# A change to a kernel

A Trainium2 kernel in raw Bass. Each change is traced through the code before it is run; then its result is given, and at the end why.

## The inputs

From the reference program:

~~~python
kernel_name = 'mk_seq_postln_d1_jaxref_r8_e00cc0'
~~~

The reference program's inputs, by name, type and shape:

~~~text
L0_attn_hidden_states: float32 [16, 256, 128]
L0_attn_in_w_cls: float32 [384, 128]
L0_attn_in_b_cls: float32 [384]
L0_attn_out_w_cls: float32 [128, 128]
L0_attn_out_b_cls: float32 [128]
L0_attn_in_w_loc: float32 [384, 128]
L0_attn_in_b_loc: float32 [384]
L0_attn_out_w_loc: float32 [128, 128]
L0_attn_out_b_loc: float32 [128]
L0_ffn_gate_w: float32 [64, 128]
L0_ffn_gate_bias: float32 [64]
L0_ffn_We_gate: float32 [64, 128, 64]
L0_ffn_We_up: float32 [64, 128, 64]
L0_ffn_We_down: float32 [64, 64, 128]
L0_ffn_Ws_gate: float32 [128, 64]
L0_ffn_Ws_up: float32 [128, 64]
L0_ffn_Ws_down: float32 [64, 128]
~~~

## The kernel

This version passes the check below. Parts that the changes do not touch are left out, as marked.

~~~python
import numpy as np
import concourse.bass as bass
from concourse import mybir
from contextlib import ExitStack
P = 128
BATCH, SEQ, E = 16, 256, 128
HEADS, DH, WIN = 16, 8, 16
NG, GH = 4, 4
TOK = BATCH * SEQ
NT = SEQ // P
QT = P - 2 * WIN
QN = [QT, QT, SEQ - 2 * QT]
NW = len(QN)
XW = QT * (NW - 1) + P
EXP, F, TOPK, NGRP, TOPG = 64, 64, 8, 8, 4
GS = EXP // NGRP
NPAIR = EXP // 2 + 1
QUARTERS = 4
QTOK = TOK // QUARTERS
SUB = 512
NSUB = QTOK // SUB
NEG = -1e30
EPS = 1e-5
ROUTE_SCALE = 2.5
SM_SCALE = 1.0 / float(np.sqrt(DH))
C_ID = 0
C_MQ = C_ID + P
C_MT = C_MQ + NW * P
C_SELM = C_MT + NW * QT
C_HEAD = C_SELM + NG * P
C_J = C_HEAD + HEADS
C_TOK = C_J + EXP + 2
C_C = C_TOK + NT * P
C_N = C_C + 3
B_QK, B_V, B_O, B_N = 0, 8 * P, 9 * P, 10 * P
W_QK = 0
W_V = W_QK + 8 * P
W_O, W_OC, W_QC, W_KC, W_VC = (W_V + P * n for n in range(1, 6))
W_G = W_VC + P
W_BQC, W_BKC, W_BVC = W_G + EXP, W_G + EXP + 1, W_G + EXP + 2
W_N = W_BVC + 1
def build(nc, x, wsmall, brows, gbias, wexp, consts, out):
    f32, f32r, bf16 = mybir.dt.float32, mybir.dt.float32r, mybir.dt.bfloat16
    ALU, ACT, AX = mybir.AluOpType, mybir.ActivationFunctionType, mybir.AxisListType
    ctx = ExitStack()
    with ctx:
        def sb(name, shape, dt=f32):
            return ctx.enter_context(nc.sbuf_tensor(name, shape, dt))
        def sem(name):
            return ctx.enter_context(nc.semaphore(name))
        def hold(eng):
            eng.sem_inc(holds, 1)
# ... lines 53 to 77 left out
        QB = sb("QB", [P, 2, NG, SEQ], f32r)
        KP = sb("KP", [P, 2, NG, XW], f32r)
        V = sb("V", [P, 2, NW, HEADS, 32])
# ... lines 81 to 126 left out
        wl = sb("wl", [P, 3, 3, P], f32r)
        wsel = sb("wsel", [P, 3, 2, F], f32r)
        SG, SU, H = (V[:].rearrange("p i w h c -> p (i w h c)")[:, NSUB * SUB * n:NSUB * SUB * (n + 1)]
                     .rearrange("p (s n) -> p s n", s=NSUB) for n in range(3))
        hh = sb("hh", [P, 3, NSUB, SUB], f32r)
        hl = sb("hl", [P, 3, NSUB, SUB], f32r)
        YT = sb("YT", [P, NSUB, SUB])
# ... lines 134 to 136 left out
        ymv = sb("ymv", [P, 4, 2])
        yve = sb("yve", [P, 4])
        yrs = sb("yrs", [P, 4])
        yo = sb("yo", [P, NSUB, 4, E])
        bank = [ctx.enter_context(nc.psum_tensor(f"bank{n}", [P, 512], f32)) for n in range(8)]
        bkF, bkB = bank[0], bank[1]
        S_bk, ST_bk = bank[2:4], bank[4:6]
        bkT, bkC = bank[6], bank[7]
        bkTb = bkT[:].bitcast(bf16)
        G_bk, U_bk, W_bk, Y_bk = bank[0:2], bank[2:4], bank[4:6], bank[6:8]
        ld_c, ld_x, ld_r, cst_ok, pool_c = sem("ld_c"), sem("ld_x"), sem("ld_r"), sem("cst_ok"), sem("pool_c")
        xfree = sem("xfree")
        xT_ps, xT_sb = sem("xT_ps"), sem("xT_sb")
        qk_ps, qk_hi, qk_sb = sem("qk_ps"), sem("qk_hi"), sem("qk_sb")
        v_ps, v_sb = sem("v_ps"), sem("v_sb")
        cu_s, cr_s = sem("cu_s"), sem("cr_s")
        s_ps, smax, m_ps, m_sb = sem("s_ps"), sem("smax"), sem("m_ps"), sem("m_sb")
        st_ps, expd, pv_ps, cn, cT_ps = sem("st_ps"), sem("expd"), sem("pv_ps"), sem("cn"), sem("cT_ps")
        b_ps = sem("b_ps")
# ... lines 156 to 158 left out
        o_ps, dveq, var_s, pw_s, x1_s = sem("o_ps"), sem("dveq"), sem("var_s"), sem("pw_s"), sem("x1_s")
        x1T_ps, x1T_sb, g_ps, th_s, wc_s, w_ps, wT_s = (sem(n) for n in (
            "x1T_ps", "x1T_sb", "g_ps", "th_s", "wc_s", "w_ps", "wT_s"))
        x1c_s, x1l_s = sem("x1c_s"), sem("x1l_s")
        holds = sem("holds")
        yq = sem("yq")
        ld_w, wh_s, wl_s, wsel_s = sem("ld_w"), sem("wh_s"), sem("wl_s"), sem("wsel_s")
        g_ps2, u_ps, w_b, sg_s, su_s, h_s, hh_s, hl_s, y_ps = (sem(n) for n in (
            "g_ps2", "u_ps", "w_b", "sg_s", "su_s", "h_s", "hh_s", "hl_s", "y_ps"))
        yT_s, yt_ps, yrr, yvar, ypw, yo_s, st_o = (sem(n) for n in (
            "yT_s", "yt_ps", "yrr", "yvar", "ypw", "yo_s", "st_o"))
        block = ctx.enter_context(nc.Block())
        NQ = 4
        NS = NW * GH
        TRIOS = NPAIR // 3
        ATQ, BKQ = 10, 17
        @block.sync
        def _(sp):
            sp.dma_start(cst[:], consts).then_inc(ld_c, 16)
            sp.dma_start(wts[:], wsmall).then_inc(ld_c, 16)
            sp.dma_start(brow[:], brows).then_inc(ld_c, 16)
            sp.dma_start(gb[:], gbias.partition_broadcast(P)).then_inc(ld_c, 16)
            xv = x.rearrange("(b t p) e -> b p t e", t=NT, p=P)
            def load_x(b, u):
                sp.dma_start(xin[:, u], xv[b]).then_inc(ld_x, 16)
            def load_residual(b):
                sp.wait_ge(xfree, b + 1)
                hold(sp)
                sp.dma_start(xres[:], xv[b]).then_inc(ld_r, 16)
            load_x(0, 0)
            sp.wait_ge(ld_x, 16)
            load_x(1, 1)
            load_residual(0)
            with sp.Fori(0, BATCH // 2 - 1) as i:
                for u in range(2):
                    sp.wait_ge(clsV, 14 * i + 7 * u + 6)
                    hold(sp)
                    load_x(2 * i + 2 + u, u)
                    load_residual(2 * i + 1 + u)
            load_residual(BATCH - 1)
            def load(j, n, pair):
                sp.wait_ge(wl_s, n)
                hold(sp)
                sp.wait_ge(ld_w, 16 * n)
                hold(sp)
                sp.dma_start(wraw[:, (j + 1) % 3], wexp[pair]).then_inc(ld_w, 16)
            ov = out.rearrange("(q t p) e -> q p t e", t=SUB // P, p=P)
            sp.dma_start(wraw[:, 0], wexp[0]).then_inc(ld_w, 16)
            def store(q, s):
                i = NSUB * q + s - NSUB
                sp.wait_ge(yo_s, i + 1)
                hold(sp)
                sp.wait_ge(st_o, 16 * i + 32)
                hold(sp)
                sp.dma_start(ov[i], yo[:, s]).then_inc(st_o, 16)
            def load_trio(q, k, stores):
                for j in range(3):
                    load(j, q * NPAIR + 3 * k + j + 1, 3 * k + j + 1)
                    if stores and j < NSUB:
                        store(q, j)
            with sp.Fori(0, TRIOS) as k:
                load_trio(0, k, False)
            with sp.Fori(1, QUARTERS) as q:
                load_trio(q, 0, False)
                load_trio(q, 1, True)
                with sp.Fori(2, TRIOS) as k:
                    load_trio(q, k, False)
            for s in range(NSUB):
                store(QUARTERS, s)
            sp.wait_ge(st_o, 16 * QUARTERS * NSUB + 32)
        @block.gpsimd
        def _(pool):
# ... lines 231 to 234 left out
            pool.memset(negmb[:], 0.0).then_inc(pool_c, 1)
            pool.memset(gtop[:], 3e38).then_inc(pool_c, 1)
            pool.memset(ctxT[:], 0.0).then_inc(pool_c, 1)
            pool.memset(cpad[:], 0.0).then_inc(pool_c, 1)
            pool.memset(neg_half[:], -0.5).then_inc(pool_c, 1)
            pool.sem_inc(x1c_s, 1)
            pool.wait_ge(pool_c, 9)
            pool.memset(V[:, :, :, :, DH:DH + 1], 1.0).then_inc(pool_c, 1)
            pool.wait_ge(pool_c, 10)
            with pool.Fori(0, BATCH) as b:
                pool.wait_ge(var_s, b + 1)
                pool.tensor_tensor(rstd[:], veps[:], neg_half[:, 0:NT], ALU.pow).then_inc(pw_s, 1)
                pool.wait_ge(x1_s, b + 1)
                pool.tensor_copy(x1_all[:, bass.ds(NT * b, NT), :], x1t[:]).then_inc(x1c_s, 1)
                pool.wait_ge(x1T_sb, 2 * b + 2)
                pool.tensor_tensor(x1Tl[:, bass.ds(SEQ * b, SEQ)], x1Tf[:],
                                   x1Th[:, bass.ds(SEQ * b, SEQ)].bitcast(f32),
                                   ALU.subtract).then_inc(x1l_s, 1)
                pool.wait_ge(wr_s, b + 1)
                pool.tensor_tensor(wn[:], wun[:], wrec[:].unsqueeze(2).broadcast_to((P, NT, EXP)),
                                   ALU.mult).then_inc(poolq, 1)
                pool.wait_ge(poolq, 3 * b + 1)
                hold(pool)
                pool.tensor_scalar(wn[:], wn[:], ROUTE_SCALE, None, ALU.mult).then_inc(poolq, 1)
                pool.wait_ge(poolq, 3 * b + 2)
                hold(pool)
                pool.tensor_copy(wcat[:, :, 0], wn[:]).then_inc(poolq, 1)
                pool.wait_ge(poolq, 3 * b + 3)
                pool.tensor_tensor(wcat[:, :, 1], wn[:], wcat[:, :, 0].bitcast(f32), ALU.subtract).then_inc(wc_s, 1)
            def low_part(j, n):
                pool.wait_ge(wh_s, n + 1)
                pool.tensor_tensor(wl[:, j], wraw[:, j], wh[:, j].bitcast(f32), ALU.subtract).then_inc(wl_s, 1)
            def low_hidden(j, s, n):
                pool.wait_ge(hh_s, NSUB * n + s + 1)
                pool.tensor_tensor(hl[:, j, s], H[:, s], hh[:, j, s].bitcast(f32),
                                   ALU.subtract).then_inc(hl_s, 1)
            pool.sem_inc(wl_s, 2)
            pool.sem_inc(hl_s, 2)
            low_part(0, 0)
            def trio(q, k, tail, start=False):
                for j in range(3):
                    n = q * NPAIR + 3 * k + j
                    if not (start and j == 0):
                        low_hidden((j + 2) % 3, 1, n - 1)
                    low_part((j + 1) % 3, n + 1)
                    low_hidden(j, 0, n)
                    if tail and j > 0:
                        inverse_out(q, j - 1)
            def inverse_out(q, s):
                pool.wait_ge(yvar, NSUB * q + s - NSUB + 1)
                pool.tensor_tensor(yrs[:], yve[:], neg_half[:], ALU.pow).then_inc(ypw, 1)
            trio(0, 0, False, True)
            with pool.Fori(1, TRIOS) as k:
                trio(0, k, False)
            with pool.Fori(1, QUARTERS) as q:
                trio(q, 0, True)
                with pool.Fori(1, TRIOS) as k:
                    trio(q, k, False)
            low_hidden(2, 1, QUARTERS * NPAIR - 1)
            for s in range(NSUB):
                inverse_out(QUARTERS, s)
        @block.scalar
        def _(act):
# ... lines 298 to 303 left out
            act.activation(brow_h[:], brow[:], ACT.Copy).then_inc(cst_ok, 1)
            act.preload_act_table(ACT.Exp)
            act.sem_inc(expd, 2)
            act.sem_inc(cu_s, 1)
            act.sem_inc(cr_s, 1)
            act.sem_inc(th_s, 1)
            act.sem_inc(wT_s, 1)
            act.sem_inc(v_sb, 1)
            def x_rows(b, u):
                act.wait_ge(xT_ps, b + 1)
                act.activation(xT[:, u, WIN:WIN + SEQ], bkF[:, 0:SEQ], ACT.Copy).then_inc(xT_sb, 1)
            def high(b, k):
                act.wait_ge(qk_ps, NQ * b + k + 1)
                act.activation(hi4[:], bkF[:], ACT.Copy).then_inc(qk_hi, 1)
            def values(b, u):
                act.wait_ge(v_ps, b + 1)
                act.activation(V[:, u, :, :, 0:DH],
                               bkF[:, 0:NW * P].rearrange("p (w h d) -> p w h d", w=NW, h=HEADS),
                               ACT.Copy).then_inc(v_sb, 1)
            def max_row(b, t):
                act.wait_ge(m_ps, NW * b + t + 1)
                act.activation(negmT[:, 0:QN[t]], bkTb[:, 0:QN[t]], ACT.Copy).then_inc(m_sb, 1)
            def exps(b, t, groups=range(GH)):
                for r in groups:
                    act.wait_ge(st_ps, NS * b + GH * t + r + 1)
                    act.activation(Pe[:, r, :, 0:QN[t]],
                                   ST_bk[r % 2][:, 0:NG * QN[t]].rearrange("p (g q) -> p g q", g=NG),
                                   ACT.Exp, scale=SM_SCALE).then_inc(expd, 1)
            def context(b, t):
                act.wait_ge(pv_ps, NW * b + t + 1)
                act.activation(cu[:, 0:NG * QN[t]], bkC[:, 0:NG * QN[t]], ACT.Copy).then_inc(cu_s, 1)
            def ctx_rows(b, t):
                act.wait_ge(cT_ps, NW * b + t + 1)
                lo = 1 if t == 0 else 0
                act.activation(ctxT[:, QT * t + lo:QT * t + QN[t]], bkT[:, lo:QN[t]],
                               ACT.Copy).then_inc(cr_s, 1)
            def x1_rows(b):
                act.wait_ge(x1T_ps, b + 1)
                act.activation(x1Tf[:], bkB[:, 0:SEQ], ACT.Copy).then_inc(x1T_sb, 1)
                act.activation(x1Th[:, bass.ds(SEQ * b, SEQ)], bkB[:, 0:SEQ], ACT.Copy).then_inc(x1T_sb, 1)
            def gate_tanh(b):
                act.wait_ge(g_ps, b + 1)
                act.activation(th[:].rearrange("p j e -> p (j e)"), bkB[:, 0:NT * EXP], ACT.Tanh,
                               scale=0.5).then_inc(th_s, 1)
            def route_rows(b):
                act.wait_ge(w_ps, b + 1)
                act.activation(wT_all[:, bass.ds(SEQ * b, SEQ)], bkB[:, 0:SEQ], ACT.Copy).then_inc(wT_s, 1)
            def batch(b, u, back, front):
                max_row(b, 0)
                if front:
                    x_rows(b + 1, 1 - u)
                exps(b, 0, range(0, 2))
                if front:
                    high(b + 1, 0)
                exps(b, 0, range(2, GH))
                max_row(b, 1)
                if back:
                    x1_rows(b - 1)
                    gate_tanh(b - 1)
                act.wait_ge(clsP, 6 * b + 1)
                act.activation(cq[:], bkB[:, 0:1], ACT.Identity, bias=wts[:, W_BQC:W_BQC + 1]).then_inc(clsA, 1)
                context(b, 0)
                exps(b, 1)
                act.wait_ge(clsV, 7 * b + 3)
                act.activation(ca[:], bkB[0:HEADS, 0:SEQ], ACT.Exp, bias=cmax[:, 1:2], scale=SM_SCALE,
                               accum_out=csum[:, 0:1]).then_inc(clsA, 1)
                if front:
                    high(b + 1, 1)
                context(b, 1)
                ctx_rows(b, 0)
                max_row(b, 2)
                if front:
                    high(b + 1, 2)
                exps(b, 2, range(0, 2))
                if front:
                    high(b + 1, 3)
                exps(b, 2, range(2, GH))
                ctx_rows(b, 1)
                if front:
                    values(b + 1, 1 - u)
                context(b, 2)
                ctx_rows(b, 2)
                if back:
                    route_rows(b - 1)
            x_rows(0, 0)
            for k in range(NQ):
                high(0, k)
            values(0, 0)
            batch(0, 0, False, True)
            with act.Fori(0, BATCH // 2 - 1) as i:
                batch(2 * i + 1, 1, True, True)
                batch(2 * i + 2, 0, True, True)
            batch(BATCH - 1, 1, True, False)
            x1_rows(BATCH - 1)
            gate_tanh(BATCH - 1)
            route_rows(BATCH - 1)
            act.preload_act_table(ACT.Silu)
            act.sem_inc(sg_s, 2)
            act.sem_inc(yT_s, 2)
            def high_part(j, n):
                act.wait_ge(ld_w, 16 * n + 16)
                act.wait_ge(y_ps, NSUB * n + 1)
                act.activation(wh[:, j], wraw[:, j], ACT.Copy).then_inc(wh_s, 1)
            def hidden(s, n):
                act.wait_ge(g_ps2, NSUB * n + s + 1)
                act.wait_ge(su_s, NSUB * n + s + 1)
                act.activation(SG[:, s], G_bk[s][:], ACT.Silu).then_inc(sg_s, 1)
            def high_hidden(j, s, n):
                act.wait_ge(h_s, NSUB * n + s + 3)
                act.activation(hh[:, j, s], H[:, s], ACT.Copy).then_inc(hh_s, 1)
            high_part(0, 0)
            def out_rows(q, s):
                act.wait_ge(y_ps, NSUB * q * NPAIR + s + 4)
                act.activation(YT[:, s], Y_bk[s][:], ACT.Copy).then_inc(yT_s, 1)
            def trio(q, k, tail, start=False):
                for j in range(3):
                    n = q * NPAIR + 3 * k + j
                    hidden(0, n)
                    if tail and j == 0:
                        out_rows(q, 0)
                    if not (start and j == 0):
                        high_hidden((j + 2) % 3, 1, n - 1)
                    high_part((j + 1) % 3, n + 1)
                    hidden(1, n)
                    if tail and j == 0:
                        out_rows(q, 1)
                    high_hidden(j, 0, n)
            trio(0, 0, False, True)
            with act.Fori(1, TRIOS) as k:
                trio(0, k, False)
            with act.Fori(1, QUARTERS) as q:
                trio(q, 0, True)
                with act.Fori(1, TRIOS) as k:
                    trio(q, k, False)
            high_hidden(2, 1, QUARTERS * NPAIR - 1)
            for s in range(NSUB):
                out_rows(QUARTERS, s)
        @block.vector
        def _(dve):
            links = {}
            def link(ins, base, chain):
                links[chain] += 1
                ins.then_inc(chain, 1)
                dve.wait_ge(chain, base + links[chain])
            dve.wait_ge(cst_ok, 6)
            dve.scalar_tensor_tensor(brow_r[:], brow_h[:].bitcast(f32), c_b[0:4], brow[:],
                                     ALU.mult, ALU.add).then_inc(cst_ok, 1)
            dve.wait_ge(pool_c, 10)
            dve.sem_inc(smax, 2)
            dve.sem_inc(cn, 1)
            dve.sem_inc(xfree, 1)
            def rows_of(b, k, u):
                dve.wait_ge(qk_hi, NQ * b + k + 1)
                g = 2 * (k % 2)
                dst, c = (QB[:, u, g:g + 2, :], c_q) if k < 2 else (KP[:, u, g:g + 2, WIN:WIN + SEQ], c_k)
                dve.scalar_tensor_tensor(dst, hi4[:].bitcast(f32).rearrange("p (a s) -> p a s", a=2), c,
                                         bkF[:].rearrange("p (a s) -> p a s", a=2),
                                         ALU.mult, ALU.add).then_inc(qk_sb, 1)
            def maxima(b, t, groups=range(GH)):
                n = QN[t]
# ... lines 464 to 473 left out
            def normalise(b, t):
                n = QN[t]
                cv = bkT[0:n, :].rearrange("p (g r c) -> p g r c", g=NG, r=GH)
                dve.wait_ge(b_ps, NW * b + t + 1)
                link(dve.reciprocal(rec[0:n], cv[:, :, :, DH]), ATQ * b, dveq)
                dve.tensor_tensor(ctxn[0:n], cv[:, :, :, 0:DH],
                                  rec[0:n].unsqueeze(3).broadcast_to((n, NG, GH, DH)), ALU.mult).then_inc(cn, 1)
            def residual(b):
                base = BKQ * b
                dve.wait_ge(o_ps, b + 1)
                dve.wait_ge(ld_r, 16 * b + 16)
                dve.tensor_tensor(rr[:].rearrange("p j e -> p (j e)"), bkB[:, 0:NT * E],
                                  xres[:].rearrange("p j e -> p (j e)"), ALU.add).then_inc(xfree, 1)
                dve.wait_ge(xfree, b + 2)
                for j in range(NT):
                    last = dve.bn_stats(st6[:, j], rr[:, j])
                link(last, base, backq)
                hold(dve)
                for j in range(NT):
                    last = dve.bn_aggr(mv[:, j], st6[:, j])
                link(last, base, backq)
                dve.tensor_scalar(veps[:], mv[:, :, 1], EPS, None, ALU.add).then_inc(var_s, 1)
            def norm1(b):
                dve.wait_ge(pw_s, b + 1)
                dve.wait_ge(x1c_s, b + 1)
                for j in range(NT):
                    last = dve.tensor_scalar(x1t[:, j], rr[:, j], mv[:, j, 0:1], rstd[:, j:j + 1],
                                             ALU.subtract, ALU.mult)
                last.then_inc(x1_s, 1)
            def group_sums(b):
                base = BKQ * b
                dve.wait_ge(th_s, b + 2)
# ... lines 506 to 512 left out
                link(dve.tensor_tensor(gs[:], g8[:, :, :, 0], g8[:, :, :, 1], ALU.add), base, backq)
            def keep_groups(b):
                base = BKQ * b
                hold(dve)
# ... lines 517 to 525 left out
                link(dve.scalar_tensor_tensor(msk[:].rearrange("p j (a s) -> p j a s", a=NGRP),
                                              gout[:].unsqueeze(3).broadcast_to((P, NT, NGRP, GS)), NEG,
                                              sc[:].rearrange("p j (a s) -> p j a s", a=NGRP),
                                              ALU.mult, ALU.add), base, backq)
            def top_experts(b):
                base = BKQ * b
                hold(dve)
# ... lines 533 to 540 left out
                link(dve.tensor_tensor(wun[:], sg[:], sel[:], ALU.mult), base, backq)
            def inverse_sums(b):
                base = BKQ * b
                link(dve.reduce_sum(wsum[:], wun[:], AX.X), base, backq)
                link(dve.tensor_scalar(wsum[:], wsum[:], 1e-20, None, ALU.add), base, backq)
                dve.reciprocal(wrec[:], wsum[:]).then_inc(wr_s, 1)
            def cls_max(b):
                dve.wait_ge(clsP, 6 * b + 3)
                link(dve.tensor_reduce(cmax[:, 0:1], bkB[0:HEADS, 0:SEQ], AX.X, ALU.max, negate=True), ATQ * b, dveq)
                dve.tensor_scalar(cmax[:, 1:2], cmax[:, 0:1], SM_SCALE, None, ALU.mult).then_inc(clsV, 1)
            def cls_probs(b):
                dve.wait_ge(clsA, 2 * b + 2)
                link(dve.reciprocal(csum[:, 1:2], csum[:, 0:1]), ATQ * b, dveq)
                dve.tensor_scalar(ca[:], ca[:], csum[:, 1:2], None, ALU.mult).then_inc(clsV, 1)
            def cls_ctx(b):
                dve.wait_ge(clsP, 6 * b + 6)
                link(dve.tensor_tensor(cmm[:], bkB[:, 0:HEADS], head_mask, ALU.mult), ATQ * b, dveq)
                link(dve.reduce_sum(cctx[:], cmm[:], AX.X), ATQ * b, dveq)
                dve.tensor_tensor(cpad[:, 0:1], cctx[:], wts[:, W_BVC:W_BVC + 1], ALU.add).then_inc(clsV, 1)
            def cls_copy(b, k, dst, cols):
                dve.wait_ge(clsP, 6 * b + k)
                dve.tensor_copy(dst, bkB[:, 0:cols]).then_inc(clsV, 1)
            def batch(b, u, back, front):
                links[dveq] = links[backq] = 0
                maxima(b, 0, range(2, GH))
                maxima(b, 1)
                if back:
                    residual(b - 1)
                    norm1(b - 1)
                if front:
                    rows_of(b + 1, 0, 1 - u)
                maxima(b, 2)
                dve.wait_ge(clsA, 2 * b + 1)
                dve.tensor_scalar(qblk[:], head_mask, cq[:, 0:1], None, ALU.mult).then_inc(clsV, 1)
                if back:
                    group_sums(b - 1)
                cls_copy(b, 2, cqt[:], HEADS)
                normalise(b, 0)
                cls_max(b)
                cls_probs(b)
                if front:
                    rows_of(b + 1, 1, 1 - u)
                if back:
                    keep_groups(b - 1)
                cls_copy(b, 4, cat[:].rearrange("p j h -> p (j h)"), NT * HEADS)
                if front:
                    rows_of(b + 1, 2, 1 - u)
                cls_copy(b, 5, cxb[:], HEADS)
                normalise(b, 1)
                if back:
                    top_experts(b - 1)
                if front:
                    rows_of(b + 1, 3, 1 - u)
                if back:
                    inverse_sums(b - 1)
                cls_ctx(b)
                if front:
                    maxima(b + 1, 0, range(0, 2))
                normalise(b, 2)
                assert links[dveq] == ATQ and links[backq] in (0, BKQ), links
            for k in range(NQ):
                rows_of(0, k, 0)
            maxima(0, 0, range(0, 2))
            batch(0, 0, False, True)
            with dve.Fori(0, BATCH // 2 - 1) as i:
                batch(2 * i + 1, 1, True, True)
                batch(2 * i + 2, 0, True, True)
            batch(BATCH - 1, 1, True, False)
            links[backq] = 0
            for part in (residual, norm1, group_sums, keep_groups, top_experts, inverse_sums):
                part(BATCH - 1)
            dve.wait_ge(x1c_s, BATCH + 1)
            dve.sem_inc(su_s, 2)
            dve.sem_inc(h_s, 2)
            dve.sem_inc(yrr, 2)
            dve.sem_inc(st_o, 32)
            def hidden(s, n, routed):
                c = NSUB * n + s
                dve.wait_ge(sg_s, c + 3)
                dve.wait_ge(u_ps, c + 1)
                dve.tensor_tensor(SU[:, s], SG[:, s], U_bk[s][:], ALU.mult).then_inc(su_s, 1)
                dve.wait_ge(su_s, c + 3)
                dve.wait_ge(hl_s, c + 1)
                if routed is None:
                    dve.tensor_copy(H[:, s], SU[:, s]).then_inc(h_s, 1)
                else:
                    dve.wait_ge(w_b, routed + s + 1)
                    dve.tensor_tensor(H[:, s], SU[:, s], W_bk[s][:], ALU.mult).then_inc(h_s, 1)
            YL = 2
            def select(j, pair):
                dve.tensor_copy(wsel[:, (j + 1) % 3], jsel[:, bass.ds(2 * pair, 2)].unsqueeze(2)
                                .broadcast_to((P, 2, F))).then_inc(wsel_s, 1)
            def add_x1(q, s):
                i = NSUB * q + s - NSUB
                dve.wait_ge(yt_ps, i + 1)
                dve.tensor_tensor(yr[:, s], W_bk[s][:].rearrange("p (t e) -> p t e", e=E),
                                  x1_all[:, bass.ds((SUB // P) * i, SUB // P), :], ALU.add).then_inc(yrr, 1)
            def statistics(q, s):
# ... lines 639 to 649 left out
            def finish(q, s):
                i = NSUB * q + s - NSUB
                dve.wait_ge(ypw, i + 1)
                dve.wait_ge(st_o, 16 * i + 16)
                for t in range(SUB // P):
                    last = dve.tensor_scalar(yo[:, s, t], yr[:, s, t], ymv[:, t, 0:1], yrs[:, t:t + 1],
                                             ALU.subtract, ALU.mult)
                last.then_inc(yo_s, 1)
                dve.wait_ge(yo_s, i + 1)
                hold(dve)
            def quarter(q, tail):
                for s in range(NSUB):
                    hidden(s, q * NPAIR, None)
                    if s == 0:
                        select(0, 0)
                if tail:
                    for s in range(NSUB):
                        add_x1(q, s)
                for j in (1, 2):
                    for s in range(NSUB):
                        hidden(s, q * NPAIR + j, q * NSUB * (NPAIR - 1) + NSUB * (j - 1))
                        if s == 0:
                            select(j, j)
                        if tail:
                            (statistics, finish)[s](q, j - 1)
                with dve.Fori(1, TRIOS) as k:
                    for j in range(3):
                        for s in range(NSUB):
                            hidden(s, q * NPAIR + 3 * k + j,
                                   q * NSUB * (NPAIR - 1) + NSUB * 3 * (k - 1) + NSUB * (j + 2))
                            if s == 0:
                                select(j, 3 * k + j)
            quarter(0, False)
            with dve.Fori(1, QUARTERS) as q:
                quarter(q, True)
            for s in range(NSUB):
                add_x1(QUARTERS, s)
            for s in range(NSUB):
                statistics(QUARTERS, s)
                finish(QUARTERS, s)
        @block.tensor
        def _(pe):
            def mm(o, a, b_, first, last):
                return pe.matmul(o, a, b_, start=first, stop=last)
            pe.wait_ge(cst_ok, 7)
            pe.wait_ge(pool_c, 10)
            def x_rows(b, u):
                pe.wait_ge(ld_x, 16 * b + 16)
                pe.wait_ge(v_sb, b + 1)
                for j in range(NT):
                    last = pe.transpose(bkF[:, P * j:P * (j + 1)], xin[:, u, j], ident)
                last.then_inc(xT_ps, 1)
            def project(b, u, k):
                if k == 0:
                    pe.wait_ge(xT_sb, b + 1)
                else:
                    pe.wait_ge(qk_sb, NQ * b + k)
                for m in range(2):
# ... lines 708 to 712 left out
            def values(b, u):
                pe.wait_ge(qk_sb, NQ * b + NQ)
                for t in range(NW):
                    o = bkF[:, P * t:P * (t + 1)]
                    mm(o, ones_r[:, 0:P], brow_r[0:2, B_V:B_V + P], True, False)
                    last = mm(o, xT[:, u, QT * t:QT * t + P], wts[:, W_V:W_V + P], False, True)
                last.then_inc(v_ps, 1)
# ... lines 720 to 732 left out
            def max_rows(b, t):
                n = QN[t]
                pe.wait_ge(mb_s, NW * b + t + 1)
                if t != 1:
                    pe.wait_ge(cr_s, NW * b + (1 if t == 0 else 2))
                hold(pe)
                pe.transpose(bkTb[:, 0:n], negmb[0:n].rearrange("p r c -> p (r c)"),
# ... lines 740 to 777 left out
            def ctx_t(b, t):
                n = QN[t]
                pe.wait_ge(cn, NW * b + t + 2)
                hold(pe)
                pe.transpose(bkT[:, 0:n], ctxn[0:n].rearrange("p g r d -> p (g r d)"),
                             ident[0:n, 0:n]).then_inc(cT_ps, 1)
            def out_proj(b):
                pe.wait_ge(cr_s, NW * (b + 1) + 1)
                pe.wait_ge(clsV, 7 * b + 7)
                pe.wait_ge(wT_s, b + 1)
                for j in range(NT):
                    o = bkB[:, P * j:P * (j + 1)]
                    mm(o, tok_r[:, j], brow_r[:, B_O:B_O + P], True, False)
                    if j == 0:
                        mm(o, cpad[:], wts[:, W_OC:W_OC + P], False, False)
                    last = mm(o, ctxT[:, P * j:P * (j + 1)], wts[:, W_O:W_O + P], False, True)
                last.then_inc(o_ps, 1)
            def x1_rows(b):
                pe.wait_ge(x1_s, b + 1)
                for j in range(NT):
                    last = pe.transpose(bkB[:, P * j:P * (j + 1)], x1t[:, j], ident)
                last.then_inc(x1T_ps, 1)
            def gate(b):
                pe.wait_ge(x1T_sb, 2 * b + 2)
                for j in range(NT):
                    last = mm(bkB[:, EXP * j:EXP * (j + 1)], x1Tf[:, P * j:P * (j + 1)],
                              wts[:, W_G:W_G + EXP], True, True)
                last.then_inc(g_ps, 1)
            def route_rows(b, cls):
                pe.wait_ge(wc_s, b + 1)
                if cls:
                    pe.wait_ge(clsV, 7 * b + 14)
                for j in range(NT):
                    last = pe.transpose(bkB[:, P * j:P * (j + 1)],
                                        wcat[:, j].bitcast(f32).rearrange("p a e -> p (a e)"), ident)
                last.then_inc(w_ps, 1)
            def cls_q(b, u):
                pe.wait_ge(th_s, b + 1)
                mm(bkB[:, 0:1], wts[:, W_QC:W_QC + P], xT[:, u, WIN:WIN + 1], True, True).then_inc(clsP, 1)
            def cls_qk(b):
                pe.wait_ge(clsV, 7 * b + 1)
                mm(bkB[:, 0:HEADS], wts[:, W_KC:W_KC + P], qblk[:], True, True).then_inc(clsP, 1)
            def cls_scores(b, u):
                pe.wait_ge(clsV, 7 * b + 2)
                mm(bkB[0:HEADS, 0:SEQ], cqt[:], xT[:, u, WIN:WIN + SEQ], True, False)
                mm(bkB[0:HEADS, 0:SEQ], qblk[:], wts[:, W_BKC:W_BKC + 1].broadcast_to((P, SEQ)),
                   False, True).then_inc(clsP, 1)
            def cls_t(b):
                pe.wait_ge(clsV, 7 * b + 4)
                hold(pe)
                for j in range(NT):
                    last = pe.transpose(bkB[:, HEADS * j:HEADS * (j + 1)], ca[:, P * j:P * (j + 1)],
                                        ident[0:HEADS, 0:HEADS])
                last.then_inc(clsP, 1)
            def cls_mean(b, u):
                pe.wait_ge(clsV, 7 * b + 5)
                for j in range(NT):
                    last = mm(bkB[:, 0:HEADS], xin[:, u, j], cat[:, j], j == 0, j == NT - 1)
                last.then_inc(clsP, 1)
            def cls_ctx(b):
                pe.wait_ge(clsV, 7 * b + 6)
                mm(bkB[:, 0:HEADS], wts[:, W_VC:W_VC + P], cxb[:], True, True).then_inc(clsP, 1)
            def batch(b, u, back, front):
                scores(b, u, 1, range(0, 2))
                if back:
                    out_proj(b - 1)
                max_rows(b, 0)
                scores(b, u, 1, range(2, GH))
                if front:
                    x_rows(b + 1, 1 - u)
                scores_t(b, u, 0, range(0, 2))
                if front:
                    project(b + 1, 1 - u, 0)
                scores_t(b, u, 0, range(2, GH))
                max_rows(b, 1)
                if back:
                    x1_rows(b - 1)
                scores(b, u, 2, range(0, 2))
                if back:
                    gate(b - 1)
                scores(b, u, 2, range(2, GH))
                cls_q(b, u)
                pv(b, u, 0)
                scores_t(b, u, 1, range(0, 2))
                cls_qk(b)
                by_queries(b, 0)
                scores_t(b, u, 1, range(2, GH))
                cls_scores(b, u)
                if front:
                    project(b + 1, 1 - u, 1)
                pv(b, u, 1)
                ctx_t(b, 0)
                cls_t(b)
                if front:
                    project(b + 1, 1 - u, 2)
                max_rows(b, 2)
                cls_mean(b, u)
                by_queries(b, 1)
                scores_t(b, u, 2, range(0, 2))
                if front:
                    project(b + 1, 1 - u, 3)
                scores_t(b, u, 2, range(2, GH))
                ctx_t(b, 1)
                cls_ctx(b)
                if front:
                    values(b + 1, 1 - u)
                pv(b, u, 2)
                if front:
                    scores(b + 1, 1 - u, 0, range(0, 2))
                by_queries(b, 2)
                if front:
                    scores(b + 1, 1 - u, 0, range(2, GH))
                ctx_t(b, 2)
                if back:
                    route_rows(b - 1, True)
            x_rows(0, 0)
            for k in range(NQ):
                project(0, 0, k)
            values(0, 0)
            scores(0, 0, 0)
            batch(0, 0, False, True)
            with pe.Fori(0, BATCH // 2 - 1) as i:
                batch(2 * i + 1, 1, True, True)
                batch(2 * i + 2, 0, True, True)
            batch(BATCH - 1, 1, True, False)
            out_proj(BATCH - 1)
            x1_rows(BATCH - 1)
            gate(BATCH - 1)
            route_rows(BATCH - 1, False)
            pe.wait_ge(wT_s, BATCH + 1)
            pe.wait_ge(x1l_s, BATCH)
            pe.wait_ge(smax, NS * BATCH + 2)
            pe.wait_ge(cn, NW * BATCH + 1)
            pe.sem_inc(y_ps, 5)
            def gate_up(j, s, q, n):
                c = NSUB * n + s
                xs = bass.ds(QTOK * q + SUB * s, SUB)
                pe.wait_ge(sg_s, c + 1)
                if s == 0:
                    pe.wait_ge(wl_s, n + 3)
                mm(G_bk[s][:], wh[:, j, 0], x1Th[:, xs], True, False)
                mm(G_bk[s][:], wh[:, j, 0], x1Tl[:, xs], False, False)
                mm(G_bk[s][:], wl[:, j, 0], x1Th[:, xs], False, True).then_inc(g_ps2, 1)
                pe.wait_ge(su_s, c + 1)
                mm(U_bk[s][:], wh[:, j, 1], x1Th[:, xs], True, False)
                mm(U_bk[s][:], wh[:, j, 1], x1Tl[:, xs], False, False)
                mm(U_bk[s][:], wl[:, j, 1], x1Th[:, xs], False, True).then_inc(u_ps, 1)
            def shares(j, s, q, n, tail):
                pe.wait_ge(h_s, NSUB * n + s + 1)
                if s == 0:
                    pe.wait_ge(wsel_s, n)
                if tail:
                    pe.wait_ge(yrr, NSUB * q + s + 1)
                mm(W_bk[s][:], wsel[:, j].rearrange("p a f -> p (a f)"),
                   wT_all[:, bass.ds(QTOK * q + SUB * s, SUB)], True, True).then_inc(w_b, 1)
            def down(j, s, q, n, first, last):
                c = NSUB * n + s
                if first:
                    pe.wait_ge(yT_s, NSUB * q + s + 1)
                pe.wait_ge(hh_s, c + 1)
                mm(Y_bk[s][:], wh[:, j, 2], hh[:, j, s], first, False)
                mm(Y_bk[s][:], wl[:, j, 2], hh[:, j, s], False, False)
                pe.wait_ge(hl_s, c + 3)
                mm(Y_bk[s][:], wh[:, j, 2], hl[:, j, s], False, last).then_inc(y_ps, 1)
            def by_tokens(q, s):
                pe.wait_ge(yT_s, NSUB * q + s + 1)
                pe.wait_ge(h_s, NSUB * NPAIR * q + s + 1)
                for t in range(SUB // P):
                    last = pe.transpose(W_bk[s][:, P * t:P * (t + 1)], YT[:, s, P * t:P * (t + 1)], ident)
                last.then_inc(yt_ps, 1)
            def quarter(q, tail):
                n0 = q * NPAIR
                for s in range(NSUB):
                    gate_up(0, s, q, n0)
                    if tail:
                        down(2, s, q, n0 - 1, False, True)
                if tail:
                    by_tokens(q, 0)
                for j in (1, 2):
                    for s in range(NSUB):
                        gate_up(j, s, q, n0 + j)
                        if tail and j == 1 and s == 0:
                            by_tokens(q, 1)
                        shares(j, s, q, n0 + j, tail and j == 1)
                        down(j - 1, s, q, n0 + j - 1, j == 1, False)
                with pe.Fori(1, TRIOS) as k:
                    for j in range(3):
                        n = q * NPAIR + 3 * k + j
                        for s in range(NSUB):
                            gate_up(j, s, q, n)
                            shares(j, s, q, n, False)
                            down((j + 2) % 3, s, q, n - 1, False, False)
            quarter(0, False)
            with pe.Fori(1, QUARTERS) as q:
                quarter(q, True)
            for s in range(NSUB):
                down(2, s, QUARTERS, QUARTERS * NPAIR - 1, False, True)
            for s in range(NSUB):
                by_tokens(QUARTERS, s)
def layouts(a):
    def f(n):
        return np.ascontiguousarray(np.asarray(a[n]))
# ... lines 980 to 983 left out
    br = np.zeros((4, B_N), np.float32)
    for part in range(2):
        for g in range(NG):
            for r in range(GH):
                h = NG * g + r
                rows = slice(part * e + DH * h, part * e + DH * (h + 1))
                for c in range(3):
                    at = P * (NG * part + g) + 32 * r + DH * c
                    ws[:, W_QK + at:W_QK + at + DH] = wl_[rows].T
                    br[0:2, B_QK + at:B_QK + at + DH] = bl[rows]
# ... lines 994 to 1003 left out
    br[2:4, B_O:B_O + P] = f("L0_attn_out_b_cls")
    we = np.zeros((NPAIR + 1, P, 3, P), np.float32)
    for at in (0, NPAIR):
        we[at, :, 0, :F], we[at, :, 1, :F], we[at, :F, 2] = f("L0_ffn_Ws_gate"), f("L0_ffn_Ws_up"), f("L0_ffn_Ws_down")
    for i, n in enumerate(("L0_ffn_We_gate", "L0_ffn_We_up")):
        we[1:NPAIR, :, i] = f(n).reshape(EXP // 2, 2, P, F).transpose(0, 2, 1, 3).reshape(EXP // 2, P, P)
    we[1:NPAIR, :, 2] = f("L0_ffn_We_down").reshape(EXP // 2, P, P)
    return {"x": f("L0_attn_hidden_states").reshape(TOK, E), "wsmall": ws, "brows": br,
            "gbias": f("L0_ffn_gate_bias"), "wexp": we, "consts": constants()}
# ... lines 1013 to 1036 left out
def kernel(**inputs):
# ... lines 1038 to 1041 left out
    args = [nc.dram_tensor(f"in_{n}", a.shape, mybir.dt.float32, kind="ExternalInput").ap()
            for n, a in arrays.items()]
    args.append(nc.dram_tensor("out_0", (TOK, E), mybir.dt.float32, kind="ExternalOutput").ap())
# ... lines 1045 to 1048 left out
~~~

## The check

Each version is built for the chip and then run in the instruction-level simulator with its race detector on. The run must end, and the outputs must be finite and agree with the reference within bounds. A version can fail by a data race, a semaphore race, a deadlock, NaN or inf, wrong values, a read of memory that it has not written, or a refusal by the build. The simulator fills memory that was never written with NaN and refuses most reads of bytes that still belong to an earlier tile.

## Change 1, to the kernel above

~~~diff
--- before.py
+++ after.py
@@ -143,7 +143,7 @@
         S_bk, ST_bk = bank[2:4], bank[4:6]
         bkT, bkC = bank[6], bank[7]
         bkTb = bkT[:].bitcast(bf16)
-        G_bk, U_bk, W_bk, Y_bk = bank[0:2], bank[2:4], bank[4:6], bank[6:8]
+        G_bk, U_bk, W_bk, Y_bk = (bank[0], bank[2]), (bank[3], bank[4]), (bank[5], bkB), bank[6:8]
         ld_c, ld_x, ld_r, cst_ok, pool_c = sem("ld_c"), sem("ld_x"), sem("ld_r"), sem("cst_ok"), sem("pool_c")
         xfree = sem("xfree")
         xT_ps, xT_sb = sem("xT_ps"), sem("xT_sb")
@@ -241,7 +241,7 @@
             pool.wait_ge(pool_c, 9)
             pool.memset(V[:, :, :, :, DH:DH + 1], 1.0).then_inc(pool_c, 1)
             pool.wait_ge(pool_c, 10)
-            with pool.Fori(0, BATCH) as b:
+            def layernorm1(b):
                 pool.wait_ge(var_s, b + 1)
                 pool.tensor_tensor(rstd[:], veps[:], neg_half[:, 0:NT], ALU.pow).then_inc(pw_s, 1)
                 pool.wait_ge(x1_s, b + 1)
@@ -250,6 +250,7 @@
                 pool.tensor_tensor(x1Tl[:, bass.ds(SEQ * b, SEQ)], x1Tf[:],
                                    x1Th[:, bass.ds(SEQ * b, SEQ)].bitcast(f32),
                                    ALU.subtract).then_inc(x1l_s, 1)
+            def expert_shares(b):
                 pool.wait_ge(wr_s, b + 1)
                 pool.tensor_tensor(wn[:], wun[:], wrec[:].unsqueeze(2).broadcast_to((P, NT, EXP)),
                                    ALU.mult).then_inc(poolq, 1)
@@ -268,6 +269,10 @@
                 pool.wait_ge(hh_s, NSUB * n + s + 1)
                 pool.tensor_tensor(hl[:, j, s], H[:, s], hh[:, j, s].bitcast(f32),
                                    ALU.subtract).then_inc(hl_s, 1)
+            with pool.Fori(0, BATCH - 1) as b:
+                layernorm1(b)
+                expert_shares(b)
+            layernorm1(BATCH - 1)
             pool.sem_inc(wl_s, 2)
             pool.sem_inc(hl_s, 2)
             low_part(0, 0)
@@ -278,6 +283,8 @@
                         low_hidden((j + 2) % 3, 1, n - 1)
                     low_part((j + 1) % 3, n + 1)
                     low_hidden(j, 0, n)
+                    if start and j == 1:
+                        expert_shares(BATCH - 1)
                     if tail and j > 0:
                         inverse_out(q, j - 1)
             def inverse_out(q, s):
@@ -394,9 +401,6 @@
                 batch(2 * i + 1, 1, True, True)
                 batch(2 * i + 2, 0, True, True)
             batch(BATCH - 1, 1, True, False)
-            x1_rows(BATCH - 1)
-            gate_tanh(BATCH - 1)
-            route_rows(BATCH - 1)
             act.preload_act_table(ACT.Silu)
             act.sem_inc(sg_s, 2)
             act.sem_inc(yT_s, 2)
@@ -425,6 +429,8 @@
                         high_hidden((j + 2) % 3, 1, n - 1)
                     high_part((j + 1) % 3, n + 1)
                     hidden(1, n)
+                    if start:
+                        (x1_rows, gate_tanh, route_rows)[j](BATCH - 1)
                     if tail and j == 0:
                         out_rows(q, 1)
                     high_hidden(j, 0, n)
@@ -607,14 +613,12 @@
                 batch(2 * i + 2, 0, True, True)
             batch(BATCH - 1, 1, True, False)
             links[backq] = 0
-            for part in (residual, norm1, group_sums, keep_groups, top_experts, inverse_sums):
-                part(BATCH - 1)
-            dve.wait_ge(x1c_s, BATCH + 1)
+            residual(BATCH - 1)
             dve.sem_inc(su_s, 2)
             dve.sem_inc(h_s, 2)
             dve.sem_inc(yrr, 2)
             dve.sem_inc(st_o, 32)
-            def hidden(s, n, routed):
+            def hidden(s, n, routed, alone=False):
                 c = NSUB * n + s
                 dve.wait_ge(sg_s, c + 3)
                 dve.wait_ge(u_ps, c + 1)
@@ -625,7 +629,7 @@
                     dve.tensor_copy(H[:, s], SU[:, s]).then_inc(h_s, 1)
                 else:
                     dve.wait_ge(w_b, routed + s + 1)
-                    dve.tensor_tensor(H[:, s], SU[:, s], W_bk[s][:], ALU.mult).then_inc(h_s, 1)
+                    dve.tensor_tensor(H[:, s], SU[:, s], W_bk[0 if alone else s][:], ALU.mult).then_inc(h_s, 1)
             YL = 2
             def select(j, pair):
                 dve.tensor_copy(wsel[:, (j + 1) % 3], jsel[:, bass.ds(2 * pair, 2)].unsqueeze(2)
@@ -658,6 +662,8 @@
                 dve.wait_ge(yo_s, i + 1)
                 hold(dve)
             def quarter(q, tail):
+                if not tail:
+                    norm1(BATCH - 1)
                 for s in range(NSUB):
                     hidden(s, q * NPAIR, None)
                     if s == 0:
@@ -667,9 +673,12 @@
                         add_x1(q, s)
                 for j in (1, 2):
                     for s in range(NSUB):
-                        hidden(s, q * NPAIR + j, q * NSUB * (NPAIR - 1) + NSUB * (j - 1))
+                        hidden(s, q * NPAIR + j, q * NSUB * (NPAIR - 1) + NSUB * (j - 1), not tail)
                         if s == 0:
                             select(j, j)
+                        if not tail:
+                            for part in (((), (group_sums,)), ((keep_groups, top_experts), (inverse_sums,)))[j - 1][s]:
+                                part(BATCH - 1)
                         if tail:
                             (statistics, finish)[s](q, j - 1)
                 with dve.Fori(1, TRIOS) as k:
@@ -901,11 +910,8 @@
                 batch(2 * i + 2, 0, True, True)
             batch(BATCH - 1, 1, True, False)
             out_proj(BATCH - 1)
-            x1_rows(BATCH - 1)
-            gate(BATCH - 1)
-            route_rows(BATCH - 1, False)
-            pe.wait_ge(wT_s, BATCH + 1)
-            pe.wait_ge(x1l_s, BATCH)
+            pe.wait_ge(x1l_s, BATCH // QUARTERS)
+            pe.wait_ge(wT_s, BATCH)
             pe.wait_ge(smax, NS * BATCH + 2)
             pe.wait_ge(cn, NW * BATCH + 1)
             pe.sem_inc(y_ps, 5)
@@ -922,13 +928,14 @@
                 mm(U_bk[s][:], wh[:, j, 1], x1Th[:, xs], True, False)
                 mm(U_bk[s][:], wh[:, j, 1], x1Tl[:, xs], False, False)
                 mm(U_bk[s][:], wl[:, j, 1], x1Th[:, xs], False, True).then_inc(u_ps, 1)
-            def shares(j, s, q, n, tail):
-                pe.wait_ge(h_s, NSUB * n + s + 1)
+            def shares(j, s, q, n, tail, alone=False):
+                o = W_bk[0] if alone else W_bk[s]
+                pe.wait_ge(h_s, NSUB * n + s + (2 if alone else 1))
                 if s == 0:
                     pe.wait_ge(wsel_s, n)
                 if tail:
                     pe.wait_ge(yrr, NSUB * q + s + 1)
-                mm(W_bk[s][:], wsel[:, j].rearrange("p a f -> p (a f)"),
+                mm(o[:], wsel[:, j].rearrange("p a f -> p (a f)"),
                    wT_all[:, bass.ds(QTOK * q + SUB * s, SUB)], True, True).then_inc(w_b, 1)
             def down(j, s, q, n, first, last):
                 c = NSUB * n + s
@@ -953,13 +960,21 @@
                         down(2, s, q, n0 - 1, False, True)
                 if tail:
                     by_tokens(q, 0)
+                else:
+                    x1_rows(BATCH - 1)
                 for j in (1, 2):
                     for s in range(NSUB):
                         gate_up(j, s, q, n0 + j)
                         if tail and j == 1 and s == 0:
                             by_tokens(q, 1)
-                        shares(j, s, q, n0 + j, tail and j == 1)
+                        shares(j, s, q, n0 + j, tail and j == 1, not tail)
                         down(j - 1, s, q, n0 + j - 1, j == 1, False)
+                    if not tail and j == 1:
+                        gate(BATCH - 1)
+                if not tail:
+                    route_rows(BATCH - 1, False)
+                    pe.wait_ge(wT_s, BATCH + 1)
+                    pe.wait_ge(x1l_s, BATCH)
                 with pe.Fori(1, TRIOS) as k:
                     for j in range(3):
                         n = q * NPAIR + 3 * k + j
~~~

### Trace

1. Hunks in order.
   - Banks: `G_bk` = banks 0, 2; `U_bk` = 3, 4; `W_bk` = 5 and `bkB` (bank 1); `Y_bk` = 6, 7 as before.
   - Pool: the loop body becomes `layernorm1(b)` and `expert_shares(b)`. The loop covers b = 0..14, then `layernorm1(15)` runs alone ahead of `sem_inc(wl_s, 2)`. `expert_shares(15)` sits in the first trio at j = 1.
   - Scalar: `x1_rows(15)`, `gate_tanh(15)`, `route_rows(15)` leave the place before the Silu preload and go into the first trio, one per j, after `hidden(1, n)`.
   - Vector: only `residual(15)` stays before the credits. `norm1(15)` opens `quarter(0)`; the other parts follow hidden products of j = 1, 2. The `x1c_s` wait goes. `hidden` gets `alone`.
   - Tensor: `x1_rows`, `gate`, `route_rows` of batch 15 move into `quarter(0)`. The waits become `x1l_s >= 4` and `wT_s >= 16`; the full waits come after j = 2. `shares` gets `alone`.

2. Does the build accept the new Python? `layernorm1(BATCH - 1)` passes a plain int, and `bass.ds(NT * b, NT)` gets 30 and 2, inside the 32 rows that b = 15 also reached before. `(x1_rows, gate_tanh, route_rows)[j]` has j = 0..2. The nested tuple in `quarter` is indexed `[j - 1][s]`, 2 by 2, with parts `()`, `(group_sums,)`, `(keep_groups, top_experts)`, `(inverse_sums,)`. `bkB` is defined before the changed bank line. No new operand changes engine or memory kind: transposes and matmuls still write PSUM, and Pool still touches SBUF names only. Nothing here stops a build.

3. Which tokens does quarter 0 need? `xs = bass.ds(QTOK * q + SUB * s, SUB)` covers tokens 0..1023, that is batches 0..3 at 256 each. `x1l_s >= BATCH // QUARTERS` = 4 covers exactly these: Pool's `x1l_s` increment for b follows its `x1T_sb` wait, hence both scalar writes for that batch. `wT_s >= 16` is the initial 1 plus `route_rows(0..14)`, so the shares of those tokens are present too. The narrower waits are sound for the data.

4. Tensor up to the experts. `out_proj(15)` needs `cr_s >= 49`, `clsV >= 112`, `wT_s >= 16`. The last is met by `route_rows(14)` in batch 15, which depends on `expert_shares(14)`, still in Pool's loop. Then come the four waits, `x1l_s >= 4` among them, and `pe.sem_inc(y_ps, 5)`. None needs batch 15's `norm1`, so tensor reaches `gate_up(0, 0, 0, 0)`.

5. `gate_up(0, 0, 0, 0)`: c = 0 and n = 0. `pe.wait_ge(sg_s, 1)` is met by scalar's `sem_inc(sg_s, 2)` after batch 15. Then, as s == 0, `pe.wait_ge(wl_s, n + 3)` asks for 3. Who supplies 3? The printed increments are Pool's `pool.sem_inc(wl_s, 2)` and `low_part`'s `.then_inc(wl_s, 1)`. The value 3 thus needs the credit and `low_part(0, 0)`.

6. Where does Pool stand? The credit and `low_part(0, 0)` come after `layernorm1(BATCH - 1)` in Pool's program. That body for b = 15 is:
   - `pool.wait_ge(var_s, 16)`: supplied by vector's `residual(15)`, which needs only `o_ps >= 16` and the residual load. Met.
   - the `pow`, giving `pw_s` 16.
   - `pool.wait_ge(x1_s, 16)`: supplied by `norm1(15)` at the head of vector's `quarter(0)`. It waits `pw_s >= 16` and `x1c_s >= 16` (credit 1 plus copies 0..14). Met.
   - the copy to `x1_all`.
   - `pool.wait_ge(x1T_sb, 2 * b + 2)`: the diff leaves this line between its hunks, inside `layernorm1`. For b = 15 it asks for 32.

7. Who brings `x1T_sb` to 32? Scalar's `x1_rows(b)` adds two. Inside `batch(b, ...)` it runs for b - 1, so batches 1..15 give `x1_rows(0..14)` and a total of 30. Could left-out scalar lines hold a starting credit? Tensor's `gate(b)` waits for the same 2b + 2 before reading `x1Tf` of batch b, so a credit of two would free it before either write of that batch; the count fits only without one. The missing two come from `x1_rows(15)`.

8. Where is scalar? After batch 15 it runs the preload, credits, and `high_part(0, 0)`: `ld_w >= 16` and `y_ps >= 1` are met, so `wh_s` becomes 1. Then comes `trio(0, 0, False, True)`, j = 0: `hidden(0, 0)` waits `g_ps2 >= 1`. The moved `x1_rows(15)` comes only after `hidden(1, 0)`, so it needs `g_ps2 >= 2` as well. Those increments are attached to the third gate matmul of `gate_up`, which step 5 leaves waiting for `wl_s`.

9. Tensor's own half closes a second loop: `x1_rows(BATCH - 1)` on tensor, which raises `x1T_ps` to 16, follows both `gate_up(0, s, 0, 0)` calls. Even if scalar were free, `act.wait_ge(x1T_ps, 16)` could not be met while tensor sits at `wl_s >= 3`.

10. The cycle in numbers:
    - tensor waits `wl_s >= 3`, value 0;
    - Pool waits `x1T_sb >= 32`, value 30;
    - scalar waits `g_ps2 >= 1`, value 0;
    - vector, past `norm1(15)`, enters `hidden(0, 0, None)`, where `sg_s >= 3` sees 2;
    - sync's first `load` waits `wl_s >= 1`, value 0.

    In the earlier program tensor and scalar ran `x1_rows(15)` before `gate_up` and `hidden`, so Pool passed. Semaphore waits hold the issuing sequencer, so no later instruction of an engine can slip ahead of them.

11. Could a race be met before the stop? Tensor issues no expert matmul, so the new bank map is never touched. `norm1(15)` writes `x1t` after `x1c_s >= 16`, which covers Pool's copy of batch 14; tensor's transpose of batch 14 precedes `out_proj(15)`, whose `o_ps` vector waited on. Scalar's `wh` write has its own buffer. The `bkB` read in `residual(15)` has no competitor, since its `o_ps` wait covers `out_proj(15)`, which had itself waited `wT_s >= 16` for scalar's `route_rows(14)`, and the next users of the bank, `x1_rows(15)` on tensor and scalar, are not reached. This closes clean.

12. The later places, briefly. `W_bk[0]` for both s under `alone` relies on `h_s >= 2n + s + 2`, which is one product later, against credit 2; that matches reuse of a single bank. `W_bk[1]` = `bkB` is used only after the `wT_s >= 17` wait. Neither is reached. Omitted bodies such as `group_sums` and `top_experts` do not bear on the cycle.

13. Weighing: the cycle tensor → Pool → scalar → tensor is built from printed waits, holds on every schedule, and nothing faulty is found before it. The forecast is that the run stops with all engines waiting at the start of the expert phase.

Verdict before the run: it deadlocks (chance of passing: 2 in 100).

### Result

The version deadlocked.

~~~text
DeadlockException: Deadlock detected!
simulate(): machine quiescent with 34 timeline(s) still parked — deadlock:
  core 0 I-1023: parked on SemWait { wait: SyncWait { sync_type: semaphore, id: 152, ant_name: Some("g_ps2"), wait_mode: sem_ge_imm, wait_value: Some(1), wait_reg: None }, receive_overhead_ns: 4 }
  core 0 I-121: parked on SemWait { wait: SyncWait { sync_type: semaphore, id: 150, ant_name: Some("wl_s"), wait_mode: sem_ge_reg, wait_value: None, wait_reg: Some("SP_tmp_118") }, receive_overhead_ns: 0 }
  core 0 I-2224: parked on SemWait { wait: SyncWait { sync_type: semaphore, id: 155, ant_name: Some("sg_s"), wait_mode: sem_ge_imm, wait_value: Some(3), wait_reg: None }, receive_overhead_ns: 11 }
  core 0 I-392: parked on SemWait { wait: SyncWait { sync_type: semaphore, id: 138, ant_name: Some("x1T_sb"), wait_mode: sem_ge_imm, wait_value: Some(32), wait_reg: None }, receive_overhead_ns: 35 }
  core 0 I-4500: parked on SemWait { wait: SyncWait { sync_type: semaphore, id: 150, ant_name: Some("wl_s"), wait_mode: sem_ge_imm, wait_value: Some(3), wait_reg: None }, receive_overhead_ns: 29 }
[cut]
~~~

## Trying a fix

Step 10 found it: `wl_s` at 3, `x1T_sb` at 32, `g_ps2` at 1 and `sg_s` at 3 are its parked waits. Behind it, `expert_shares(15)` at j = 1 awaits `inverse_sums`, behind `hidden(1, 2)`'s `hl_s >= 6`; Pool reaches 5 first. Both Pool placements need mending.

~~~diff
--- before.py
+++ after.py
@@ -273,8 +273,8 @@
                 layernorm1(b)
                 expert_shares(b)
-            layernorm1(BATCH - 1)
             pool.sem_inc(wl_s, 2)
             pool.sem_inc(hl_s, 2)
             low_part(0, 0)
+            layernorm1(BATCH - 1)
             def trio(q, k, tail, start=False):
                 for j in range(3):
@@ -283,7 +283,7 @@
                         low_hidden((j + 2) % 3, 1, n - 1)
                     low_part((j + 1) % 3, n + 1)
+                    if start and j == 2:
+                        expert_shares(BATCH - 1)
                     low_hidden(j, 0, n)
-                    if start and j == 1:
-                        expert_shares(BATCH - 1)
                     if tail and j > 0:
                         inverse_out(q, j - 1)
~~~

`low_part(0, 0)` needs only `wh_s >= 1`, so tensor gets `wl_s` 3 and reaches `x1_rows(15)`. At j = 2 `low_hidden(1, 1, 1)` first brings `hl_s` to 6, and the shares precede `low_hidden(2, 0, 2)`, whose `hh_s` lies behind scalar's `route_rows(15)`. The counts through the first trio close. The risk is a race in the newly reached bank sharing, or a left-out line that constrains batch 15. Chance of passing: 85 in 100.

The patched version passed the check.

The pass confirms that both moves together let the run end with right outputs; the patched version was not run on a chip. The patch cures the fault. Neither hunk was run alone, so the second cycle rests on the count of `hl_s`. Given up: Pool takes the shares of batch 15 one j later, and `low_part(1, 1)` still stands behind the wait for `x1T_sb` 32. No printed line calls for another mend.

## Why change 1 failed

The rule comes from the code: each engine runs its waits in program order, so work that supplies a wait must not stand behind one that depends on it. It decides both cycles, the one that stopped the run and the one behind it over `hl_s`. In the kernel before the change, scalar and tensor finished `x1_rows(BATCH - 1)` ahead of the expert phase, and Pool finished the shares of batch 15 before its first `low_hidden`. A chip would hang too: the waits are real semaphore waits, and the Trainium skill's hang-debugging page lists unsatisfiable waits as a cause.

The trace in hindsight. The forecast before the run was right. Steps 5 to 10 decided it, and they hold. Step 7 inferred from `gate(b)` that the left-out scalar lines give `x1T_sb` no credit; the parked wait for 32 confirms that the count stayed below it.

Step 12 looked at later places but missed the second cycle, which no run reached. The patched version lacks it: `expert_shares(BATCH - 1)` stands at j = 2, behind the fourth `low_hidden` call. It must also stand ahead of `low_hidden(2, 0, 2)`, since that call waits for `hh_s >= 5`, which scalar supplies after `route_rows(BATCH - 1)`.

To carry over. When a last iteration is moved into the next phase on several engines, list each wait in the moved body and check that its supplier does not stand behind a wait that needs credits or work placed after that body.
